# Overlap of the last cross-attention store with the first feed-forward tile loads: residual and x2 buffers and their semaphores moved to the outer scope

A Trainium2 kernel in raw Bass, reviewed for correctness before it was run.

## The reference

~~~python
import numpy as np
import jax
import jax.numpy as jnp
def _softmax(x, axis=-1):
    return jax.nn.softmax(x, axis=axis)
def _gelu(x):
    return jax.nn.gelu(x, approximate=True)
def _silu(x):
    return jax.nn.silu(x)
def _sigmoid(x):
    return jax.nn.sigmoid(x)
def _layernorm(x, axis=-1, eps=1e-05):
    m = jnp.mean(x, axis=axis, keepdims=True)
    v = jnp.var(x, axis=axis, keepdims=True)
    return (x - m) / jnp.sqrt(v + eps)
def _scatter_add(tgt, idx, src, axis=0):
    return tgt.at[idx].add(src)
def _segment_sum(src, seg, n):
    return jax.ops.segment_sum(src, seg, n)
kernel_name = 'mk_decoder_postln_d1_seqx_r2_d5f379'
def setup_inputs(seed: int=0):
    np.random.seed(seed)
    _w = jnp.asarray
    def _rec_inputs():
        import jax
        import jax.numpy as jnp
        _rk = jax.random.key(seed)
        x = -0.0002928 + 1 * jax.random.normal(jax.random.fold_in(_rk, 1), (2, 2048, 512), jnp.float32)
        _lenS = 2048 - jax.random.randint(jax.random.fold_in(_rk, 7), (2,), 0, max(1, 2048 // 4) + 1, jnp.int32)
        _lenS2 = 77 - jax.random.randint(jax.random.fold_in(_rk, 8), (2,), 0, max(1, 77 // 4) + 1, jnp.int32)
        _ctx_1024P = jax.random.normal(jax.random.fold_in(_rk, 11), (2, 16, 512), jnp.float32)
        _ctx_1024c = jax.random.dirichlet(jax.random.fold_in(_rk, 511), 0.3 * jnp.ones((16,), jnp.float32), (2, 77))
        _ctx_1024t = jnp.einsum('bsk,bkd->bsd', _ctx_1024c, _ctx_1024P)
        _ctx_1024t = _ctx_1024t * jax.lax.rsqrt(jnp.mean(jnp.square(_ctx_1024t)) + 1e-12) * 0.953939
        ctx_1024 = -1.39393e-06 + 0.999914 * (_ctx_1024t + 0.3 * jax.random.normal(jax.random.fold_in(_rk, 611), (2, 77, 512), jnp.float32))
        _validS = jnp.arange(2048)[None, :] < _lenS[:, None]
        _validS2 = jnp.arange(77)[None, :] < _lenS2[:, None]
        _causal = jnp.tril(jnp.ones((2048, 2048), dtype=bool))
        mask_BxSxS2_ik1 = jnp.where(jnp.broadcast_to(_validS2[:, None, :], (2, 2048, 77)), 1, 0).astype(jnp.int32)
        return (x, ctx_1024, mask_BxSxS2_ik1)
    x, ctx_1024, mask_BxSxS2_ik1 = _rec_inputs()
    def _L0_attn_setup():
        import jax, jax.numpy as jnp
        import numpy as np
        D_MODEL = 512
        N_HEADS = 16
        TREE_DEPTH = 5
        B, T = (2, 512)
        key = jax.random.key(seed)
        k1, k2, k3, k4 = jax.random.split(key, 4)
        sc = 1.0 / np.sqrt(D_MODEL)
        return {'x': jax.random.normal(k1, (B, T, D_MODEL), dtype=jnp.float32), 'Wp': jax.random.normal(k2, (D_MODEL, N_HEADS * TREE_DEPTH), dtype=jnp.float32) * sc, 'bp': jnp.zeros((N_HEADS * TREE_DEPTH,), dtype=jnp.float32), 'Wv': jax.random.normal(k3, (D_MODEL, D_MODEL), dtype=jnp.float32) * sc, 'Wo': jax.random.normal(k4, (D_MODEL, D_MODEL), dtype=jnp.float32) * sc}
    _L0_attn_all = _L0_attn_setup()
    _L0_attn_in = {k: v for k, v in _L0_attn_all.items() if k in ('Wp', 'bp', 'Wv', 'Wo')}
    del _L0_attn_all
    def _L0_xattn_setup():
        import jax, jax.numpy as jnp
        import numpy as np
        B, S, D, H = (2, 1024, 512, 16)
        DK = D // H
        def _split_heads(x):
            b, s, _ = x.shape
            return x.reshape(b, s, H, DK).transpose(0, 2, 1, 3)
        key = jax.random.key(seed)
        ks = jax.random.split(key, 13)
        scale = 1.0 / np.sqrt(D)
        return {'query': jax.random.normal(ks[0], (B, S, D), jnp.float32), 'key': jax.random.normal(ks[1], (B, S, D), jnp.float32), 'value': jax.random.normal(ks[2], (B, S, D), jnp.float32), 'mask': jax.random.randint(ks[3], (B, S, S), 0, 2, jnp.int32), 'Wq': jax.random.normal(ks[4], (D, D), jnp.float32) * scale, 'bq': jnp.zeros((D,), jnp.float32), 'Wk': jax.random.normal(ks[5], (D, D), jnp.float32) * scale, 'bk': jnp.zeros((D,), jnp.float32), 'Wv': jax.random.normal(ks[6], (D, D), jnp.float32) * scale, 'bv': jnp.zeros((D,), jnp.float32), 'Wo': jax.random.normal(ks[7], (D, D), jnp.float32) * scale, 'bo': jnp.zeros((D,), jnp.float32)}
    _L0_xattn_all = _L0_xattn_setup()
    _L0_xattn_in = {k: v for k, v in _L0_xattn_all.items() if k in ('Wq', 'bq', 'Wk', 'bk', 'Wv', 'bv', 'Wo', 'bo')}
    del _L0_xattn_all
    def _L0_ffn_setup():
        import jax, jax.numpy as jnp
        import numpy as np
        HIDDEN = 512
        INNER = 2048
        def _weight_quant(w):
            scale = 1.0 / jnp.clip(jnp.mean(jnp.abs(w)), 1e-05)
            wq = jnp.clip(jnp.round(w * scale), -1.0, 1.0) / scale
            return w + jax.lax.stop_gradient(wq - w)
        def _act_quant(x):
            scale = 127.0 / jnp.clip(jnp.max(jnp.abs(x), axis=-1, keepdims=True), 1e-05)
            xq = jnp.clip(jnp.round(x * scale), -128.0, 127.0) / scale
            return x + jax.lax.stop_gradient(xq - x)
        def _bitlinear(x, w):
            return jnp.einsum('bsi,oi->bso', _act_quant(x), _weight_quant(w))
        key = jax.random.key(seed)
        k0, k1, k2, k3 = jax.random.split(key, 4)
        x = jax.random.normal(k0, (4, 1024, HIDDEN), dtype=jnp.float32)
        w_gate = jax.random.normal(k1, (INNER, HIDDEN), dtype=jnp.float32) / np.sqrt(HIDDEN)
        w_up = jax.random.normal(k2, (INNER, HIDDEN), dtype=jnp.float32) / np.sqrt(HIDDEN)
        w_down = jax.random.normal(k3, (HIDDEN, INNER), dtype=jnp.float32) / np.sqrt(INNER)
        return {'x': x, 'w_gate': w_gate, 'w_up': w_up, 'w_down': w_down}
    _L0_ffn_all = _L0_ffn_setup()
    _L0_ffn_in = {k: v for k, v in _L0_ffn_all.items() if k in ('w_gate', 'w_up', 'w_down')}
    del _L0_ffn_all
    return {'x': x, 'ctx_1024': ctx_1024, 'mask_BxSxS2_ik1': mask_BxSxS2_ik1, 'L0_attn_Wp': _L0_attn_in['Wp'], 'L0_attn_bp': _L0_attn_in['bp'], 'L0_attn_Wv': _L0_attn_in['Wv'], 'L0_attn_Wo': _L0_attn_in['Wo'], 'L0_xattn_Wq': _L0_xattn_in['Wq'], 'L0_xattn_bq': _L0_xattn_in['bq'], 'L0_xattn_Wk': _L0_xattn_in['Wk'], 'L0_xattn_bk': _L0_xattn_in['bk'], 'L0_xattn_Wv': _L0_xattn_in['Wv'], 'L0_xattn_bv': _L0_xattn_in['bv'], 'L0_xattn_Wo': _L0_xattn_in['Wo'], 'L0_xattn_bo': _L0_xattn_in['bo'], 'L0_ffn_w_gate': _L0_ffn_in['w_gate'], 'L0_ffn_w_up': _L0_ffn_in['w_up'], 'L0_ffn_w_down': _L0_ffn_in['w_down']}
def reference(x, ctx_1024, mask_BxSxS2_ik1, L0_attn_Wp, L0_attn_bp, L0_attn_Wv, L0_attn_Wo, L0_xattn_Wq, L0_xattn_bq, L0_xattn_Wk, L0_xattn_bk, L0_xattn_Wv, L0_xattn_bv, L0_xattn_Wo, L0_xattn_bo, L0_ffn_w_gate, L0_ffn_w_up, L0_ffn_w_down):
    import jax
    import jax.numpy as jnp
    def _L0_attn_ref(x, Wp, bp, Wv, Wo):
        import jax, jax.numpy as jnp
        import numpy as np
        D_MODEL = 512
        N_HEADS = 16
        TREE_DEPTH = 5
        B, T = (2, 512)
        Bc, Tc, d = x.shape
        H, Dt = (N_HEADS, TREE_DEPTH)
        dh = d // H
        paths = jax.nn.sigmoid(x @ Wp + bp).reshape(Bc, Tc, H, Dt).transpose(0, 2, 1, 3)
        pq = paths[:, :, :, None, :]
        pk = paths[:, :, None, :, :]
        agree = pq * pk + (1.0 - pq) * (1.0 - pk)
        sim = jnp.cumprod(agree, axis=-1).sum(axis=-1) / Dt
        causal_mask = jnp.triu(jnp.ones((Tc, Tc), dtype=bool), k=1)
        sim = jnp.where(causal_mask[None, None], -jnp.inf, sim)
        attn = jax.nn.softmax(sim, axis=-1)
        V = (x @ Wv).reshape(Bc, Tc, H, dh).transpose(0, 2, 1, 3)
        ctx = jnp.einsum('bhqk,bhkd->bhqd', attn, V)
        ctx = ctx.transpose(0, 2, 1, 3).reshape(Bc, Tc, d)
        return ctx @ Wo
    def _L0_xattn_ref(query, key, value, mask, Wq, bq, Wk, bk, Wv, bv, Wo, bo):
        import jax, jax.numpy as jnp
        import numpy as np
        B, S, D, H = (2, 1024, 512, 16)
        DK = D // H
        def _split_heads(x):
            b, s, _ = x.shape
            return x.reshape(b, s, H, DK).transpose(0, 2, 1, 3)
        q = _split_heads(query @ Wq + bq)
        k = _split_heads(key @ Wk + bk)
        v = _split_heads(value @ Wv + bv)
        scores = jnp.einsum('bhqd,bhkd->bhqk', q, k) / jnp.sqrt(jnp.float32(DK))
        scores = jnp.where(mask[:, None, :, :] == 0, jnp.float32(-1000000000.0), scores)
        p_attn = jax.nn.softmax(scores, axis=-1)
        x = jnp.einsum('bhqk,bhkd->bhqd', p_attn, v)
        x = x.transpose(0, 2, 1, 3).reshape(query.shape[0], -1, D)
        return x @ Wo + bo
    def _L0_ffn_ref(x, w_gate, w_up, w_down):
        import jax, jax.numpy as jnp
        import numpy as np
        HIDDEN = 512
        INNER = 2048
        def _weight_quant(w):
            scale = 1.0 / jnp.clip(jnp.mean(jnp.abs(w)), 1e-05)
            wq = jnp.clip(jnp.round(w * scale), -1.0, 1.0) / scale
            return w + jax.lax.stop_gradient(wq - w)
        def _act_quant(x):
            scale = 127.0 / jnp.clip(jnp.max(jnp.abs(x), axis=-1, keepdims=True), 1e-05)
            xq = jnp.clip(jnp.round(x * scale), -128.0, 127.0) / scale
            return x + jax.lax.stop_gradient(xq - x)
        def _bitlinear(x, w):
            return jnp.einsum('bsi,oi->bso', _act_quant(x), _weight_quant(w))
        gate = jax.nn.silu(_bitlinear(x, w_gate))
        up = _bitlinear(x, w_up)
        return _bitlinear(gate * up, w_down)
    x = _layernorm(x + _L0_attn_ref(x, L0_attn_Wp, L0_attn_bp, L0_attn_Wv, L0_attn_Wo), axis=-1)
    x = _layernorm(x + _L0_xattn_ref(x, ctx_1024, ctx_1024, mask_BxSxS2_ik1, L0_xattn_Wq, L0_xattn_bq, L0_xattn_Wk, L0_xattn_bk, L0_xattn_Wv, L0_xattn_bv, L0_xattn_Wo, L0_xattn_bo), axis=-1)
    x = _layernorm(x + _L0_ffn_ref(x, L0_ffn_w_gate, L0_ffn_w_up, L0_ffn_w_down), axis=-1)
    return x
_drawn_inputs = setup_inputs
def setup_inputs(seed=0):
    import zlib
    import numpy as np
    out = dict(_drawn_inputs(seed))
    spreads = {'L0_attn_bp': (0.0, 0.8),
     'L0_xattn_bq': (0.0, 0.358),
     'L0_xattn_bk': (0.0, 0.8),
     'L0_xattn_bv': (0.0, 0.1),
     'L0_xattn_bo': (0.0, 0.1)}
    factors = {'L0_attn_Wp': 8.0}
    for name, (base, spread) in spreads.items():
        noise = np.random.default_rng([zlib.crc32(name.encode()), seed]).standard_normal(out[name].shape)
        drawn = base * np.exp(spread * noise) if base else spread * noise
        out[name] = jnp.asarray(drawn.astype(out[name].dtype))
    for name, factor in factors.items():
        out[name] = (out[name] * factor).astype(out[name].dtype)
    return out
~~~

## The kernel before

This version passed the check below.

Parts that the change does not touch are left out, as marked.

~~~python
from contextlib import ExitStack
import concourse.bass as bass
from concourse import mybir
ACT = mybir.ActivationFunctionType
ALU = mybir.AluOpType
AX_X = mybir.AxisListType.X
F32 = mybir.dt.float32
F16 = mybir.dt.float16
BF16 = mybir.dt.bfloat16
I32 = mybir.dt.int32
P = 128
D = 512
H = 16
DH = D // H
DEPTH = 5
NF = 2**DEPTH
CH = 512
NT = CH // P
ND = D // P
QUADS = H // 4
EPS = 1e-5
ROUND = 1.5 * 2.0**23
MASKED = -1e9 * 32.0**0.5
HUGE = 2.0**100
CAUSAL = -30000.0
class Steps:
    def __init__(self, sem, per=1):
        self.sem, self.per = sem, per
    def start(self, eng):
        eng.sem_inc(self.sem, 2 * self.per)
    def part(self, item, n):
        return item * self.per + (2 * self.per + n)
    def done(self, item):
        return self.part(item, self.per)
    def done_two_before(self, item):
        return self.part(item, -self.per)
# ... lines 37 to 52 left out
def build(nc, x, ctx, mask, Wp, bp, Wv, Wo, Wq, bq, Wk, bk, Wv2, bv, Wo2, bo, w_gate, w_up, w_down, out):
    B, S, _ = x.shape
    S2 = ctx.shape[1]
    INNER = w_gate.shape[0]
    core = Core()
    core.B, core.S, core.S2, core.INNER = B, S, S2, INNER
    with ExitStack() as stack:
        core.psum = stack.enter_context(nc.psum_tensor("psum", [P, 8, 512], F32))
        def sb(name, shape, dt=F32):
            return stack.enter_context(nc.sbuf_tensor(name, shape, dt))
# ... lines 63 to 74 left out
        def scratch(name, shape, dt=F32):
            return nc.dram_tensor(name, shape, dt, kind="Internal").ap()
        core.feat_d = scratch("feat_d", [B * H, 2, NF, S], F16)
        core.v_d = scratch("v_d", [B * QUADS, S, P])
        core.ctxT_d = scratch("ctxT_d", [B * QUADS, P, S])
        core.x2_d = scratch("x2_d", [B * S, D])
        constants(nc, core)
        features_and_values(nc, core, x, Wp, bp, Wv, (ctx, Wk, bk, Wv2, bv), (w_gate, w_up, w_down))
        core.xw = {n: sb(f"xw_{n}", [P, ND, D]) for n in ("o", "q", "o2")}
        core.bq_col = sb("bq_col", [P, ND])
        core.bo_all = sb("bo_all", [P, D])
        core.tree_cT = sb("tree_ctxT", [P, ND, CH])
        core.tree_cT_loaded = stack.enter_context(nc.semaphore("tree_ctxT_loaded"))
        core.xw_loaded = stack.enter_context(nc.semaphore("xw_loaded"))
        tree_attention(nc, core, Wo, Wq, bq, Wo2, bo)
        cross_attention(nc, core, x, mask)
        feed_forward(nc, core, out)
def constants(nc, core):
    with ExitStack() as stack:
        made = stack.enter_context(nc.semaphore("constants_made"))
        block = stack.enter_context(nc.Block())
        @block.gpsimd
        def _(pool):
            pool.memset(core.identity[:], 0.0).then_inc(made, 1)
            pool.memset(core.causal[:], 0.0).then_inc(made, 1)
            pool.memset(core.ones[:], 1.0).then_inc(made, 1)
            pool.memset(core.minus_half[:], -0.5).then_inc(made, 1)
            pool.memset(core.eps[:], EPS).then_inc(made, 1)
            pool.memset(core.idle[:], 0.0).then_inc(made, 1)
            pool.wait_ge(made, 6)
            pool.affine_select(out=core.identity[:], in_=core.identity[:], compare_op=ALU.not_equal, fill=1.0,
# ... lines 106 to 114 left out
def cross_keys_values(nc, core, ctx, Wk, bk, Wv2, bv, load_next):
    B, S2 = core.B, core.S2
    keyT, value = core.xkeyT, core.xvalue
    with ExitStack() as stack:
        def sb(name, shape, dt=F32):
            return stack.enter_context(nc.sbuf_tensor(name, shape, dt))
        def sem(name):
            return stack.enter_context(nc.semaphore(name))
# ... lines 123 to 132 left out
        def _(sp):
            sp.dma_start(wk[:], Wk.rearrange("(d p) n -> p d n", p=P)).then_inc(loaded, 16)
            sp.dma_start(wv[:], Wv2.rearrange("(d p) n -> p d n", p=P)).then_inc(loaded, 16)
            sp.dma_start(cs[:], ctx.rearrange("b s d -> s b d")).then_inc(loaded, 16)
            with nc.allow_non_contiguous_dma(reason="one bias to a partition"):
                sp.dma_start(bk_col[:], bk.rearrange("(m p) -> p m", p=P)).then_inc(loaded, 16)
            sp.dma_start(bv_all[:], bv.rearrange("(a n) -> a n", a=1).broadcast_to([P, D])).then_inc(loaded, 16)
            load_next(sp)
        @block.tensor
        def _(pe):
            pe.wait_ge(loaded, 80)
            for b in range(B):
                for d in range(ND):
# ... lines 146 to 160 left out
        def _(dve):
# ... lines 162 to 167 left out
            dve.wait_ge(cleared, B)
            dve.wait_ge(loaded, 80)
            for m in range(QUADS):
                dve.wait_ge(made, m + 1)
# ... lines 172 to 181 left out
def features_and_values(nc, core, x, Wp, bp, Wv, cross, weights):
    B, S = core.B, core.S
    BLOCKS = core.INNER * D // P // P
    QB = BLOCKS // NT
    STEPS = S // CH
    NZ = H * DEPTH
    HALF = (D + NZ) // 2
    with ExitStack() as stack:
        def sb(name, shape, dt=F32):
            return stack.enter_context(nc.sbuf_tensor(name, shape, dt))
        def sem(name):
            return stack.enter_context(nc.semaphore(name))
# ... lines 194 to 199 left out
        def load_x(sp, b, i):
            sp.dma_start(xs[b][:], x[b].rearrange("(i t p) d -> i p t d", t=NT, p=P)[i]).then_inc(x_loaded[b], 16)
        def first_loads(sp):
            sp.dma_start(w_vz[:, :, 0:D], Wv.rearrange("(d p) n -> p d n", p=P)).then_inc(w_loaded, 16)
# ... lines 204 to 241 left out
        TURN, VZ, FT = (0, 1), ((2, 3), (4, 5)), (6, 7)
# ... lines 243 to 255 left out
        def _(sp):
            stored.start(sp)
            def load(k, b, i):
                sp.wait_ge(x_turned.sem, x_turned.done_two_before(k))
                load_x(sp, b, i)
            def store(k, b, i):
                sp.wait_ge(v_kept.sem, v_kept.done(k))
                sp.wait_ge(z_kept.sem, z_kept.done(k))
# ... lines 264 to 278 left out
        def _(pe):
# ... lines 280 to 324 left out
            def turn_features(k, b, i, sums, ternaries):
                pe.wait_ge(split.sem, split.done(k))
                if ternaries is None:
                    pe.wait_ge(t_kept.sem, t_kept.part(i if sums is not None else STEPS - 1, 0))
                else:
                    pe.wait_ge(t_kept.sem, t_kept.part(ternaries, NT - 1))
# ... lines 331 to 350 left out
        def _(act):
# ... lines 352 to 363 left out
            def keep_v(k, b, t):
                act.wait_ge(vz_made.sem, vz_made.part(k, t + 1))
                if t == 0:
                    act.wait_ge(stored.sem, stored.done_two_before(k))
                nc.scalar.activation(vs[b][:, t, 0:HALF], bank[VZ[t % 2][0]][:, 0:HALF],
                                     ACT.Copy).then_inc(v_kept.sem, 1)
# ... lines 370 to 378 left out
            def main(k, b, i, sums, ternaries):
                keep_xT(k, b, 0)
                for t in range(1, NT):
                    keep_xT(k, b, t)
                    keep_v(k, b, t - 1)
                    if ternaries is not None:
                        round_weight(ternaries, t - 1)
                        if t >= 2:
                            keep_ternary(ternaries, t - 2)
                keep_v(k, b, NT - 1)
                if ternaries is not None:
                    round_weight(ternaries, NT - 1)
                    keep_ternary(ternaries, NT - 2)
                act.wait_ge(z_kept.sem, z_kept.done(k))
                nc.scalar.activation(zs[b][:], zs[b][:], ACT.Tanh, scale=0.5).then_inc(tanh_done.sem, 1)
            def keep_features(k, b, i, sums, ternaries):
                act.wait_ge(stored.sem, stored.part(k, 0))
                for t in range(NT):
                    act.wait_ge(f_turned.sem, f_turned.part(k, t + 1))
                    nc.scalar.activation(featT[:, :, t * P:(t + 1) * P],
                                         bank[FT[t % 2]].bitcast(F16).rearrange("p (g q) -> p g q", q=P),
                                         ACT.Copy).then_inc(f_kept.sem, 1)
                if ternaries is not None:
                    keep_ternary(ternaries, NT - 1)
            steady = schedule(main, keep_features)
            with act.Fori(0, STEPS - 1) as i:
                steady(i)
            steady(STEPS - 1, last=True)
        @block.gpsimd
        def _(pool):
            for n, w in enumerate(weights):
                for q in range(NT):
                    if n:
                        pool.wait_ge(ternary_made.sem, ternary_made.part(n - 1, q + 1))
                    for first in range(0, QB, 4):
                        c, r = divmod(q * QB + first, w.shape[0] // P)
                        pool.dma_start(natural[q][:, first * P:(first + 4) * P].rearrange("p (r e) -> p r e", e=P),
                                       w.rearrange("(r p) (c e) -> c p r e", p=P, e=P)[c][:, r:r + 4])                            .then_inc(nat_loaded[q], 16)
        @block.vector
        def _(dve):
            z_kept.start(dve)
            split.start(dve)
            nat_summed.start(dve)
            nat_scaled.start(dve)
            ternary_made.start(dve)
            nc.vector.memset(prods[:, :, 0:1], 1.0).then_inc(const_made, 1)
            for m in range(DEPTH):
                lo = 0 if m == 0 else 2**m
                c = (2.0**-m - 2.0**-DEPTH) ** 0.5
                nc.vector.memset(coeff[:, lo:2**(m + 1)], c).then_inc(const_made, 1)
            dve.wait_ge(const_made, 1 + DEPTH)
            WLINKS = 2 + NT
            dve.wait_ge(w_loaded, 48)
            def sum_weight(n, q):
                dve.wait_ge(nat_loaded[q], n * (4 * QB) + 4 * QB)
                ins = nc.vector.tensor_reduce(row_sums[:, q:q + 1], natural[q][:], AX_X, ALU.add,
                                              apply_absolute_value=True)
# ... lines 436 to 451 left out
            def main(k, b, i, sums, ternaries):
# ... lines 453 to 455 left out
                for t in range(NT):
                    dve.wait_ge(vz_made.sem, vz_made.part(k, t + 1))
                    if t == 0:
                        dve.wait_ge(split.sem, split.done_two_before(k))
                        dve.wait_ge(stored.sem, stored.done_two_before(k))
                    nc.vector.tensor_copy(vs[b][:, t, HALF:D], bank[VZ[t % 2][1]][:, 0:D - HALF])
                    nc.vector.tensor_tensor(zs[b][:, t], bank[VZ[t % 2][1]][:, D - HALF:HALF], bp_all[:],
# ... lines 463 to 486 left out
def tree_attention(nc, core, Wo, Wq, bq, Wo2, bo):
    B, S = core.B, core.S
    ITEMS = B * QUADS
    QC = S // CH
    STEPS = [(qc, kt) for qc in range(QC) for kt in range(NT * (qc + 1))]
    GROUPS = [(qc, g) for qc in range(QC) for g in range(qc + 1)]
    with ExitStack() as stack:
        def sb(name, shape, dt=F32):
            return stack.enter_context(nc.sbuf_tensor(name, shape, dt))
        def sem(name):
            return stack.enter_context(nc.semaphore(name))
# ... lines 498 to 503 left out
        LOADS = 7
# ... lines 505 to 514 left out
        NUM, DEN = (4, 5), (6, 7)
        LAG, DEN_LAG = 1, 3
# ... lines 517 to 524 left out
        def _(sp):
            stored.start(sp)
            def load(j, c):
                sp.wait_ge(pv_done.sem, pv_done.part(j, STEPS.index((QC - 1, NT * c + NT - 1)) + 1 - len(STEPS)))
                heads = core.feat_d.rearrange("(j h) s f (c t) -> j c s f h t", h=4, t=CH)[j, c]
                for s in range(2):
                    for r in range(2):
                        lo = (2 * s + r) * NF
                        sp.dma_start(keyT[lo:lo + NF, c], heads[s]).then_inc(loaded[c], 16)
                both = core.feat_d.rearrange("(j h) s f (c t) -> j c (s f) h t", h=4, t=CH)[j, c]
                for r in range(2):
                    sp.dma_start(queryT[2 * r * NF:2 * (r + 1) * NF, c], both).then_inc(loaded[c], 16)
                sp.dma_start(value[:, c], core.v_d.rearrange("j (c t p) e -> j c p t e", t=NT, p=P)[j, c])\
                  .then_inc(loaded[c], 16)
            def store(j, c):
                sp.wait_ge(normed.sem, normed.part(j, c + 1))
                sp.dma_start(core.ctxT_d.rearrange("j p (c t) -> j c p t", t=CH)[j, c], ctxT[c % 2][:])\
# ... lines 542 to 563 left out
        def _(pe):
            for s in (scored, pv_done, den_done):
                s.start(pe)
            def scores(j, n, u):
                qc, kt = STEPS[n]
                q0 = first(qc, kt)
                if kt == 0 and u == 0:
                    pe.wait_ge(loaded[qc], (j + 1) * (16 * LOADS))
                pe.wait_ge(exped.sem, exped.part(j, 2 * n + u - 1))
                for h in (2 * u, 2 * u + 1):
# ... lines 574 to 625 left out
        def _(dve):
            summed.start(dve)
            normed.start(dve)
            CHAIN = len(GROUPS) * (NT - 2) + QC
            with dve.Fori(0, ITEMS) as j:
# ... lines 631 to 643 left out
                def normalise(qc):
                    g = sum(c + 1 for c in range(qc + 1)) - 1
                    dve.wait_ge(den_done.sem, den_done.part(j, g + 1))
                    own.link(nc.vector.reciprocal(inverse[:], psum[:, DEN[qc % 2], :]))
                    dve.wait_ge(pv_done.sem, pv_done.part(j, NT * (g + 1)))
                    dve.wait_ge(stored.sem, stored.part(j, qc - 1))
                    nc.vector.tensor_tensor(ctxT[qc % 2][:], psum[:, NUM[qc % 2], :], inverse[:],
                                            ALU.mult).then_inc(normed.sem, 1)
                for g, (qc, k) in enumerate(GROUPS):
                    sum_group(g)
                    if k == 0 and qc:
                        normalise(qc - 1)
                normalise(QC - 1)
def load_tree_context(core, sp, b, c):
    sp.dma_start(core.tree_cT[:], core.ctxT_d[b * QUADS:(b + 1) * QUADS].rearrange(
        "m p (i t) -> i p m t", t=CH)[c]).then_inc(core.tree_cT_loaded, 16)
class Course:
    def __init__(self, segments):
        self.segments = segments
        self.unrolled = [(s, turn, n, job) for s, (jobs, turns) in enumerate(segments) for turn in range(turns)
                         for n, job in enumerate(jobs)]
        self.at = {(s, turn, n): k for k, (s, turn, n, _) in enumerate(self.unrolled)}
    def run(self, eng, take):
        for s, (jobs, turns) in enumerate(self.segments):
            if turns == 1:
                for n, job in enumerate(jobs):
                    take(Here(self, s, n, 0), job)
            else:
                with eng.Fori(0, turns) as i:
                    for n, job in enumerate(jobs):
                        take(Here(self, s, n, i), job)
class Here:
    def __init__(self, course, s, n, i):
        self.course, self.s, self.n, self.i = course, s, n, i
    def each_turn(self, value_at):
        turns = self.course.segments[self.s][1]
        values = [value_at(self.course.at[self.s, turn, self.n]) for turn in range(turns)]
        if turns == 1:
            return values[0]
        grows = values[1] - values[0]
        assert values == [values[0] + grows * turn for turn in range(turns)]
        return self.i * grows + values[0]
class Signal:
    def __init__(self, sem, steps):
        self.sem, self.steps = sem, steps
    def counted(self, course, k):
        return sum(self.steps(job) for _, _, _, job in course.unrolled[:k + 1])
    def wait(self, eng, here, job):
        unrolled = here.course.unrolled
        def last(k):
            while k >= 0 and unrolled[k][3][:len(job)] != job:
                k -= 1
            return k
        first = here.course.at[here.s, 0, here.n]
        if last(first) < 0:
            return
        eng.wait_ge(self.sem, here.each_turn(lambda k: self.counted(here.course, last(k))))
def cross_attention(nc, core, x, mask):
    B, S, S2 = core.B, core.S, core.S2
    CHUNKS = S // CH
    KW = 4 * S2
    with ExitStack() as stack:
        def sb(name, shape, dt=F32):
            return stack.enter_context(nc.sbuf_tensor(name, shape, dt))
        def sem(name):
            return stack.enter_context(nc.semaphore(name))
        keyT, value = core.xkeyT, core.xvalue
        wo, wq, wo2 = (core.xw[n] for n in ("o", "q", "o2"))
        bq_col, bo_all = core.bq_col, core.bo_all
        cT = [sb(f"cT{b}", [P, ND, CH]) for b in range(B)]
        tree_cT, x_in = core.tree_cT, sb("x_in", [P, NT, D])
        mask_in = sb("mask_in", [P, NT, S2], I32)
        xs = [sb(f"res{b}", [P, NT, D]) for b in range(B)]
        xT = sb("resT", [P, ND, CH])
        qT = sb("qT", [P, QUADS, CH])
        cap = [sb(f"cap{b}", [P, NT, S2]) for b in range(B)]
        soft = [sb(f"soft{t}", [P, H, S2]) for t in range(NT)]
        top = sb("top", [P, H])
        total = sb("total", [P, H])
        inverse = [sb(f"inv{t}", [P, H, 1]) for t in range(NT)]
        softT = [sb(f"softT{n}", [S2, H * P]) for n in range(2)]
        stats = sb("ln_stats", [P, NT, 6])
        moments = [sb(f"moments{b}", [P, NT, 2]) for b in range(B)]
        rstd = [sb(f"rstd{b}", [P, NT]) for b in range(B)]
        psum = core.psum
        banks = {"scores": (0,) * NT, "softT": (0,) * NT, "weigh": (4,) * NT,
                 "out2": (5, 6, 7, 5), "out": (6, 7, 5, 6), "turn": (7, 5, 6, 7), "query": (5, 6, 7, 6)}
        WIDE = ("scores", "softT")
        BY_DVE, BY_ACT = ("out", "out2", "scores"), ("turn", "query", "softT", "weigh")
        def phase(soft_of, other, end_of_last, next_one, next_of_soft):
            s, o = soft_of, other
            out2 = [("out2", o, t) for t in range(NT)] if end_of_last is not None else [None] * NT
            end = [("norm2", o), ("store", o, end_of_last)] if end_of_last is not None else []
            first = [("out", o, t) for t in range(NT)] if next_one is not None else [None] * NT
            cap, norm1 = [("cap", o)] if any(first) else [], [("norm1", o)] if any(first) else []
            load = [("load", s, next_of_soft)] if next_of_soft is not None else []
            turned = [("turn", o, t) for t in range(NT)] + [("bias", o)] if any(first) else []
            query = [("query", o, m) for m in range(QUADS)] if any(first) else [None] * QUADS
            if next_one is None:
                return [("scores", s, 0), out2[0], ("exp", s, 0), ("scores", s, 1), out2[1], ("exp", s, 1),
                        ("invert", s, 0), ("scores", s, 2), out2[2], ("exp", s, 2), ("invert", s, 1),
                        ("scores", s, 3), out2[3], ("exp", s, 3), ("invert", s, 2), ("softT", s, 0)] + end + [
                            ("weigh", s, 0), ("softT", s, 1), ("invert", s, 3), ("out2", s, 0), ("weigh", s, 1),
                            ("softT", s, 2), ("out2", s, 1), ("weigh", s, 2), ("softT", s, 3), ("out2", s, 2),
                            ("weigh", s, 3), ("out2", s, 3), ("norm2", s), ("store", s, end_of_last)]
            jobs = [("scores", s, 0), out2[0], out2[1], ("exp", s, 0), ("invert", s, 0), ("scores", s, 1), out2[2],
                    ("softT", s, 0), out2[3], ("exp", s, 1), ("invert", s, 1), ("scores", s, 2)]
            jobs += end + cap + [("exp", s, 2), ("invert", s, 2), first[0], ("softT", s, 1), first[1], first[2],
                                 ("weigh", s, 0), first[3], ("softT", s, 2), ("weigh", s, 1)]
            jobs += load + norm1 + [("scores", s, 3)] + turned + [("weigh", s, 2)]
            jobs += [("exp", s, 3), query[0], ("invert", s, 3), query[1], ("softT", s, 3), query[2], query[3],
                     ("weigh", s, 3)]
            return [job for job in jobs if job]
        assert B == 2 and NT == 4 and QUADS == 4
        course = Course([
            ([("load", 0, 0), ("cap", 0)] + [("out", 0, t) for t in range(NT)] + [("load", 1, 0), ("norm1", 0)]
             + [("turn", 0, t) for t in range(NT)] + [("bias", 0)] + [("query", 0, m) for m in range(QUADS)], 1),
            (phase(0, 1, None, 0, 1), 1),
            (phase(1, 0, 0, 1, 1) + phase(0, 1, 0, 1, 2), CHUNKS - 2),
            (phase(1, 0, CHUNKS - 2, CHUNKS - 1, CHUNKS - 1), 1),
            (phase(0, 1, CHUNKS - 2, CHUNKS - 1, None), 1),
            (phase(1, 0, CHUNKS - 1, None, None), 1),
        ])
        def kinds(*names, by=1):
            return lambda job: by if job[0] in names else 0
        LOADS = 2
        loaded = Signal(sem("x_chunk_loaded"), kinds("load", by=16 * LOADS))
        ctx_loaded = Signal(core.tree_cT_loaded, kinds("load", by=16))
        stored = Signal(sem("x2_stored"), kinds("store", by=16))
        made = Signal(sem("x_made"), kinds(*BY_DVE, *BY_ACT))
        kept = {"dve": Signal(sem("x_kept_by_dve"), kinds(*BY_DVE)), "act": Signal(sem("x_kept_by_act"), kinds(*BY_ACT))}
        aggregated = Signal(sem("ln_aggregated"), lambda job: job[0] in ("out", "out2") and job[2] == NT - 1)
        rooted = Signal(sem("ln_rooted"), kinds("norm1", "norm2"))
        normed = Signal(sem("ln_normed"), kinds("norm1", "norm2"))
        biased = Signal(sem("residual_biased"), kinds("bias"))
        capped = Signal(sem("cap_made"), kinds("cap"))
        shifted = Signal(sem("scores_shifted"), kinds("scores"))
        exped = Signal(sem("x_exped"), kinds("exp"))
        inverted = Signal(sem("sums_inverted"), kinds("invert"))
        scaled = Signal(sem("probs_scaled"), kinds("invert"))
        dve_chain, pool_chain = sem("x_dve_chain"), sem("x_pool_chain")
        block = stack.enter_context(nc.Block())
        def bank(job):
            return psum[:, banks[job[0]][job[2]], :]
        def wait_free(eng, here, job):
            def places(j):
                first = banks[j[0]][j[2]]
                return set(range(first, first + 4)) if j[0] in WIDE else {first}
            k = here.course.at[here.s, 0, here.n] - 1
            while k >= 0:
                j = here.course.unrolled[k][3]
                if j[0] in banks and places(j) & places(job):
                    kept["dve" if j[0] in BY_DVE else "act"].wait(eng, here, j)
                    return
                k -= 1
        @block.sync
        def _(sp):
            def take(here, job):
                if job[0] not in ("load", "store"):
                    return
                b = job[1]
                c = here.i + job[2]
                if job[0] == "load":
                    kept["dve"].wait(sp, here, ("out",))
                    if (here.s, here.n) != (0, 0):
                        load_tree_context(core, sp, b, c)
                    sp.dma_start(mask_in[:], mask[b].rearrange("(i t p) k -> i p t k", t=NT, p=P)[c])\
                      .then_inc(loaded.sem, 16)
                    sp.dma_start(x_in[:], x[b].rearrange("(i t p) d -> i p t d", t=NT, p=P)[c])\
                      .then_inc(loaded.sem, 16)
                else:
                    normed.wait(sp, here, ("norm2", b))
                    sp.dma_start(core.x2_d[b * S:(b + 1) * S].rearrange("(i t p) d -> i p t d", t=NT, p=P)[c],
                                 xs[b][:]).then_inc(stored.sem, 16)
                    if here.n == len(here.course.segments[here.s][0]) - 1:
                        stored.wait(sp, here, job)
            course.run(sp, take)
        @block.tensor
        def _(pe):
            pe.wait_ge(core.xw_loaded, 80)
            def rows_times(of, t, out, w):
                for d in range(ND):
                    last = nc.tensor.matmul(out, of[:, d, t * P:(t + 1) * P], w[:, d, :],
                                            start=(d == 0), stop=(d == ND - 1))
                return last
            def take(here, job):
                kind = job[0]
                if kind not in banks:
                    return
                b, t = job[1:]
                if kind == "out":
                    ctx_loaded.wait(pe, here, ("load", b))
                elif kind == "turn":
                    normed.wait(pe, here, ("norm1", b))
# ... lines 838 to 925 left out
        LINKS = {"out": 3, "out2": 3, "norm1": NT - 1, "norm2": NT - 1, "scores": 1, "invert": 1, "cap": 1}
# ... lines 927 to 931 left out
        def _(dve):
            def take(here, job):
# ... lines 934 to 938 left out
                if kind in ("out", "out2"):
                    t = job[2]
                    if kind == "out":
                        loaded.wait(dve, here, ("load", b))
                    else:
                        biased.wait(dve, here, ("bias", b))
                    if kind == "out" and t == 0:
                        stored.wait(dve, here, ("store", b))
                    made.wait(dve, here, job)
                    nc.vector.tensor_tensor(xs[b][:, t], bank(job), (x_in if kind == "out" else xs[b])[:, t], ALU.add).then_inc(kept["dve"].sem, 1)
                    kept["dve"].wait(dve, here, job)
                    own.link(nc.vector.bn_stats(stats[:, t], xs[b][:, t]))
# ... lines 951 to 985 left out
                else:
                    loaded.wait(dve, here, ("load", b))
                    own.link(nc.vector.tensor_scalar(cap[b][:], mask_in[:], 0.0, HUGE, ALU.not_equal, ALU.mult))
                    nc.vector.tensor_scalar(cap[b][:], cap[b][:], MASKED, None, ALU.add).then_inc(capped.sem, 1)
                    capped.wait(dve, here, job)
            course.run(dve, take)
def feed_forward(nc, core, out):
    B, S, INNER = core.B, core.S, core.INNER
    TILES = B * S // P
    NI = INNER // P
    NC = INNER // CH
    with ExitStack() as stack:
        def sb(name, shape, dt=F32):
            return stack.enter_context(nc.sbuf_tensor(name, shape, dt))
        def sem(name):
            return stack.enter_context(nc.semaphore(name))
        U = 4
        gateT, upT = (core.ternaryT[:, n, :].rearrange("p (d i) -> p d i", d=ND) for n in (0, 1))
        downT = core.ternaryT[:, 2, :].rearrange("p (c d) -> p c d", d=D)
        x2 = [sb(f"x2_{n}", [P, D]) for n in range(U)]
        xr = [sb(f"xr{n}", [P, D]) for n in range(2)]
        xq = [sb(f"xq{n}", [P, D], BF16) for n in range(2)]
        xqT = [sb(f"xqT{n}", [P, ND, P], BF16) for n in range(2)]
        hid = [sb(f"hid{n}", [P, INNER]) for n in range(2)]
        hq = [sb(f"hq{n}", [P, INNER], BF16) for n in range(2)]
        hqT = [sb(f"hqT{n}", [P, NI, P], BF16) for n in range(2)]
        y = [sb(f"y{n}", [P, D]) for n in range(2)]
        xsc = [sb(f"xsc{n}", [P, 3]) for n in range(2)]
        hsc = [sb(f"hsc{n}", [P, 3]) for n in range(2)]
        dequant127 = sb("dequant127", [P, 3])
        undo = [sb(f"undo{n}", [P, 2]) for n in range(2)]
        undo_down = [sb(f"undo_down{n}", [P, 1]) for n in range(2)]
        stats = [sb(f"stats{n}", [P, 6]) for n in range(2)]
        moments = [sb(f"mom{n}", [P, 2]) for n in range(2)]
        rstd = [sb(f"rs{n}", [P, 1]) for n in range(2)]
        loaded = [sem(f"x2_loaded{n}") for n in range(U)]
        stores = sem("out_stores")
        stored = Steps(sem("y_stored"))
        x_maxed = Steps(sem("x_magnitude"))
        h_maxed = Steps(sem("h_magnitude"))
        undo_ready = Steps(sem("undo_ready"))
        undo_down_ready = Steps(sem("undo_down_ready"))
        xq_ready = Steps(sem("xq_ready"))
        xq_turned = Steps(sem("xq_turned"))
        xqT_kept = Steps(sem("xqT_kept"))
        gate_made = Steps(sem("gate_made"), NC)
        up_made = Steps(sem("up_made"), NC)
        silu_done = Steps(sem("silu_done"), NC)
        hid_done = Steps(sem("hid_done"), NC)
        h_scaled = Steps(sem("h_scale_ready"))
        h_rounded = Steps(sem("h_rounded"))
# ... lines 1037 to 1042 left out
        normed = Steps(sem("y_normed"))
        prep_chain, hid_chain, fin_chain, pool_chain = (sem(f"ff_{n}_chain") for n in ("prep", "hid", "fin", "pool"))
        psum = core.psum
        XT, GATE, UP, HT, DOWN = 0, (1, 2), (3, 4), (5, 6), 7
        block = stack.enter_context(nc.Block())
        def tiles(eng, slot):
            def peeled(t):
                slot(t, t, 0, *(0 <= t + ahead < TILES for ahead in (2, 1, 0, -1, -2)))
            for t in range(-2, 2):
                peeled(t)
            turns = (TILES - 4) // U
            with eng.Fori(0, turns) as i:
                for u in range(U):
                    slot(i * U + (2 + u), 2 + u, i, True, True, True, True, True)
            for t in range(2 + U * turns, TILES + 2):
                peeled(t)
        @block.sync
        def _(sp):
            stored.start(sp)
            rows = core.x2_d.rearrange("(t p) d -> t p d", p=P)
            outs = out.rearrange("b (t p) d -> (b t) p d", p=P)
            def load(t, n):
                sp.dma_start(x2[n % U][:], rows[t]).then_inc(loaded[n % U], 16)
            def store(t, n):
                sp.wait_ge(normed.sem, normed.done(t))
                sp.dma_start(outs[t], y[n % 2][:]).then_inc(stores, 16)
                sp.wait_ge(stores, (t + 1) * 16)
                sp.sem_inc(stored.sem, 1)
            def slot(t, n, i, prep, turn, hid, down, fin):
                if fin:
                    sp.wait_ge(aggregated.sem, aggregated.part(t, -1))
                if prep:
                    load(t + 2, n + 2)
                if fin:
                    store(t - 2, n - 2)
            tiles(sp, slot)
        @block.tensor
        def _(pe):
            for s in (xq_turned, gate_made, up_made, hq_turned, down_made):
                s.start(pe)
            def turn_x(t, n):
                pe.wait_ge(xq_ready.sem, xq_ready.done(t))
                pe.wait_ge(xqT_kept.sem, xqT_kept.part(t, 0))
                for d in range(ND):
                    last = nc.tensor.transpose(psum[:, XT, :].bitcast(BF16)[:, d * P:(d + 1) * P],
                                               xq[n % 2][:, d * P:(d + 1) * P], core.identityb[:])
                last.then_inc(xq_turned.sem, 1)
            def gate_up(t, n, c):
# ... lines 1091 to 1107 left out
            def down_product(t, n):
# ... lines 1109 to 1113 left out
                last.then_inc(down_made.sem, 1)
            def slot(t, n, i, prep, turn, hid, down, fin):
                for c in range(NC):
                    if hid:
# ... lines 1118 to 1126 left out
        def _(act):
# ... lines 1128 to 1147 left out
            def round_hidden(t, n):
                act.wait_ge(h_scaled.sem, h_scaled.done(t))
                nc.scalar.activation(hid[n % 2][:], hid[n % 2][:], ACT.Copy, bias=ROUND,
                                     scale=hsc[n % 2][:, 2:3]).then_inc(h_rounded.sem, 1)
            def slot(t, n, i, prep, turn, hid, down, fin):
                for c in range(NC):
                    if hid:
# ... lines 1155 to 1163 left out
        def _(pool):
# ... lines 1165 to 1179 left out
            def undo_of_hidden(t, n):
                pool.wait_ge(x_maxed.sem, x_maxed.done(t))
                nc.gpsimd.tensor_tensor(undo[n % 2][:], dequant127[:, 0:2], bc(xsc[n % 2][:, 0:1], [P, 2]),
                                        ALU.mult).then_inc(undo_ready.sem, 1)
            def slot(t, n, i, prep, turn, hid, down, fin):
                if fin:
                    normalise(t - 2, n - 2)
# ... lines 1187 to 1192 left out
        def _(dve):
# ... lines 1194 to 1202 left out
            def prepare(t, n, i):
                own = Chain(dve, prep_chain, 4, t)
                turn = (n // U + 1) if isinstance(t, int) else i + (n // U + 1)
                dve.wait_ge(loaded[n % U], turn * 16)
                dve.wait_ge(undo_ready.sem, undo_ready.done_two_before(t))
                sc = xsc[n % 2]
# ... lines 1209 to 1234 left out
            def add_residual(t, n):
                own = Chain(dve, fin_chain, 3, t)
                dve.wait_ge(undo_down_ready.sem, undo_down_ready.done(t))
                dve.wait_ge(down_made.sem, down_made.done(t))
                dve.wait_ge(stored.sem, stored.done_two_before(t))
                own.link(nc.vector.scalar_tensor_tensor(out=y[n % 2][:], in0=psum[:, DOWN, :],
                                                        scalar=undo_down[n % 2][:, 0:1], in1=x2[n % U][:],
# ... lines 1242 to 1244 left out
                nc.vector.bn_aggr(moments[n % 2][:], stats[n % 2][:]).then_inc(aggregated.sem, 1)
            def slot(t, n, i, prep, turn, hid, down, fin):
                for c in range(NC):
                    if hid:
# ... lines 1249 to 1259 left out
_INS = ["x", "ctx_1024", "mask_BxSxS2_ik1", "L0_attn_Wp", "L0_attn_bp", "L0_attn_Wv", "L0_attn_Wo", "L0_xattn_Wq",
        "L0_xattn_bq", "L0_xattn_Wk", "L0_xattn_bk", "L0_xattn_Wv", "L0_xattn_bv", "L0_xattn_Wo", "L0_xattn_bo",
        "L0_ffn_w_gate", "L0_ffn_w_up", "L0_ffn_w_down"]
def kernel(**inputs):
# ... lines 1264 to 1268 left out
    for name in _INS:
        a = np.ascontiguousarray(inputs[name])
        arrays[f"in_{name}"] = a
        args.append(nc.dram_tensor(f"in_{name}", a.shape, mybir.dt.from_np(a.dtype), kind="ExternalInput").ap())
    shape = inputs["x"].shape
    out = nc.dram_tensor("out_x", shape, F32, kind="ExternalOutput").ap()
# ... lines 1275 to 1278 left out
~~~

## The change

The change removes the stall between cross-attention and the feed-forward phase. The residual buffers, the four x2 tile buffers and their semaphores now live across both phases. The sync engine can therefore load x2 tiles 0 and 1 before the final cross-attention store, and leave that store in flight past the end of the block. The feed-forward phase waits for all the x2 stores only in slot `t == 1`, before it needs rows outside the first stored chunk.

~~~diff
--- before.py
+++ after.py
@@ -17,8 +17,9 @@
 CH = 512
 NT = CH // P
 ND = D // P
 QUADS = H // 4
+U = 4
 EPS = 1e-5
 ROUND = 1.5 * 2.0**23
 MASKED = -1e9 * 32.0**0.5
 HUGE = 2.0**100
@@ -86,8 +87,12 @@
         core.tree_cT = sb("tree_ctxT", [P, ND, CH])
         core.tree_cT_loaded = stack.enter_context(nc.semaphore("tree_ctxT_loaded"))
         core.xw_loaded = stack.enter_context(nc.semaphore("xw_loaded"))
         tree_attention(nc, core, Wo, Wq, bq, Wo2, bo)
+        core.res = [sb(f"res{b}", [P, NT, D]) for b in range(B)]
+        core.x2_stored = stack.enter_context(nc.semaphore("x2_stored"))
+        core.x2_tiles = [sb(f"x2_{n}", [P, D]) for n in range(U)]
+        core.x2_loaded = [stack.enter_context(nc.semaphore(f"x2_loaded{n}")) for n in range(U)]
         cross_attention(nc, core, x, mask)
         feed_forward(nc, core, out)
 def constants(nc, core):
     with ExitStack() as stack:
@@ -412,9 +417,10 @@
                         pool.wait_ge(ternary_made.sem, ternary_made.part(n - 1, q + 1))
                     for first in range(0, QB, 4):
                         c, r = divmod(q * QB + first, w.shape[0] // P)
                         pool.dma_start(natural[q][:, first * P:(first + 4) * P].rearrange("p (r e) -> p r e", e=P),
-                                       w.rearrange("(r p) (c e) -> c p r e", p=P, e=P)[c][:, r:r + 4])                            .then_inc(nat_loaded[q], 16)
+                                       w.rearrange("(r p) (c e) -> c p r e", p=P, e=P)[c][:, r:r + 4])\
+                            .then_inc(nat_loaded[q], 16)
         @block.vector
         def _(dve):
             z_kept.start(dve)
             split.start(dve)
@@ -656,8 +662,11 @@
                 normalise(QC - 1)
 def load_tree_context(core, sp, b, c):
     sp.dma_start(core.tree_cT[:], core.ctxT_d[b * QUADS:(b + 1) * QUADS].rearrange(
         "m p (i t) -> i p m t", t=CH)[c]).then_inc(core.tree_cT_loaded, 16)
+def load_x2(core, sp, t, n):
+    sp.dma_start(core.x2_tiles[n % U][:], core.x2_d.rearrange("(t p) d -> t p d", p=P)[t])\
+      .then_inc(core.x2_loaded[n % U], 16)
 class Course:
     def __init__(self, segments):
         self.segments = segments
         self.unrolled = [(s, turn, n, job) for s, (jobs, turns) in enumerate(segments) for turn in range(turns)
@@ -712,9 +721,9 @@
         bq_col, bo_all = core.bq_col, core.bo_all
         cT = [sb(f"cT{b}", [P, ND, CH]) for b in range(B)]
         tree_cT, x_in = core.tree_cT, sb("x_in", [P, NT, D])
         mask_in = sb("mask_in", [P, NT, S2], I32)
-        xs = [sb(f"res{b}", [P, NT, D]) for b in range(B)]
+        xs = core.res
         xT = sb("resT", [P, ND, CH])
         qT = sb("qT", [P, QUADS, CH])
         cap = [sb(f"cap{b}", [P, NT, S2]) for b in range(B)]
         soft = [sb(f"soft{t}", [P, H, S2]) for t in range(NT)]
@@ -763,14 +772,15 @@
             (phase(1, 0, CHUNKS - 2, CHUNKS - 1, CHUNKS - 1), 1),
             (phase(0, 1, CHUNKS - 2, CHUNKS - 1, None), 1),
             (phase(1, 0, CHUNKS - 1, None, None), 1),
         ])
+        LAST = (len(course.segments) - 1, len(course.segments[-1][0]) - 1)
         def kinds(*names, by=1):
             return lambda job: by if job[0] in names else 0
         LOADS = 2
         loaded = Signal(sem("x_chunk_loaded"), kinds("load", by=16 * LOADS))
         ctx_loaded = Signal(core.tree_cT_loaded, kinds("load", by=16))
-        stored = Signal(sem("x2_stored"), kinds("store", by=16))
+        stored = Signal(core.x2_stored, kinds("store", by=16))
         made = Signal(sem("x_made"), kinds(*BY_DVE, *BY_ACT))
         kept = {"dve": Signal(sem("x_kept_by_dve"), kinds(*BY_DVE)), "act": Signal(sem("x_kept_by_act"), kinds(*BY_ACT))}
         aggregated = Signal(sem("ln_aggregated"), lambda job: job[0] in ("out", "out2") and job[2] == NT - 1)
         rooted = Signal(sem("ln_rooted"), kinds("norm1", "norm2"))
@@ -811,13 +821,15 @@
                       .then_inc(loaded.sem, 16)
                     sp.dma_start(x_in[:], x[b].rearrange("(i t p) d -> i p t d", t=NT, p=P)[c])\
                       .then_inc(loaded.sem, 16)
                 else:
+                    if (here.s, here.n) == LAST:
+                        sp.wait_ge(core.x2_stored, 16)
+                        for t in range(2):
+                            load_x2(core, sp, t, t)
                     normed.wait(sp, here, ("norm2", b))
                     sp.dma_start(core.x2_d[b * S:(b + 1) * S].rearrange("(i t p) d -> i p t d", t=NT, p=P)[c],
                                  xs[b][:]).then_inc(stored.sem, 16)
-                    if here.n == len(here.course.segments[here.s][0]) - 1:
-                        stored.wait(sp, here, job)
             course.run(sp, take)
         @block.tensor
         def _(pe):
             pe.wait_ge(core.xw_loaded, 80)
@@ -998,12 +1010,11 @@
         def sb(name, shape, dt=F32):
             return stack.enter_context(nc.sbuf_tensor(name, shape, dt))
         def sem(name):
             return stack.enter_context(nc.semaphore(name))
-        U = 4
         gateT, upT = (core.ternaryT[:, n, :].rearrange("p (d i) -> p d i", d=ND) for n in (0, 1))
         downT = core.ternaryT[:, 2, :].rearrange("p (c d) -> p c d", d=D)
-        x2 = [sb(f"x2_{n}", [P, D]) for n in range(U)]
+        x2, loaded = core.x2_tiles, core.x2_loaded
         xr = [sb(f"xr{n}", [P, D]) for n in range(2)]
         xq = [sb(f"xq{n}", [P, D], BF16) for n in range(2)]
         xqT = [sb(f"xqT{n}", [P, ND, P], BF16) for n in range(2)]
         hid = [sb(f"hid{n}", [P, INNER]) for n in range(2)]
@@ -1017,9 +1028,8 @@
         undo_down = [sb(f"undo_down{n}", [P, 1]) for n in range(2)]
         stats = [sb(f"stats{n}", [P, 6]) for n in range(2)]
         moments = [sb(f"mom{n}", [P, 2]) for n in range(2)]
         rstd = [sb(f"rs{n}", [P, 1]) for n in range(2)]
-        loaded = [sem(f"x2_loaded{n}") for n in range(U)]
         stores = sem("out_stores")
         stored = Steps(sem("y_stored"))
         x_maxed = Steps(sem("x_magnitude"))
         h_maxed = Steps(sem("h_magnitude"))
@@ -1058,22 +1068,21 @@
                 peeled(t)
         @block.sync
         def _(sp):
             stored.start(sp)
-            rows = core.x2_d.rearrange("(t p) d -> t p d", p=P)
             outs = out.rearrange("b (t p) d -> (b t) p d", p=P)
-            def load(t, n):
-                sp.dma_start(x2[n % U][:], rows[t]).then_inc(loaded[n % U], 16)
             def store(t, n):
                 sp.wait_ge(normed.sem, normed.done(t))
                 sp.dma_start(outs[t], y[n % 2][:]).then_inc(stores, 16)
                 sp.wait_ge(stores, (t + 1) * 16)
                 sp.sem_inc(stored.sem, 1)
             def slot(t, n, i, prep, turn, hid, down, fin):
                 if fin:
                     sp.wait_ge(aggregated.sem, aggregated.part(t, -1))
-                if prep:
-                    load(t + 2, n + 2)
+                if isinstance(t, int) and t == 1:
+                    sp.wait_ge(core.x2_stored, 16 * core.B * (core.S // CH))
+                if prep and not (isinstance(t, int) and t < 0):
+                    load_x2(core, sp, t + 2, n + 2)
                 if fin:
                     store(t - 2, n - 2)
             tiles(sp, slot)
         @block.tensor
~~~

## The check

The check is the build for the chip, then a run in the instruction-level simulator with its race detector on. The run must end, and the outputs must be finite and agree with the reference within bounds. The ways it can end:

A. it passes
B. a data race: two accesses to the same memory (SBUF, PSUM or DRAM) that nothing orders, a PSUM bank conflict among them
C. a semaphore race: a wait that different increments can meet, or an increment or clear that is not ordered with a wait and can change what the wait sees
D. deadlock or hang: instructions wait on each other for ever, whether the build finds the cycle, the simulator stops, or the run times out
E. NaN or inf turns up in an output or on the way
F. wrong values: finite, but they differ from the reference by more than the check allows
G. a read of memory that was never written or still holds another tile's data, or an access out of bounds
H. the build refuses the kernel: no space, an operand or instruction that the hardware rules do not allow, or a check of the builder such as low-precision accumulation
I. the chip stops the program with an error

## The review, before the run

**x2_d in DRAM, write before read.** With S = 2048 and CH = 512, CHUNKS is 4. The stores run (0,0), (1,0), (0,1), (1,1) in the looped segment, then (0,2), (1,2), (0,3), (1,3). That is 8 stores, or 128 on `x2_stored`.

The early wait is `sp.wait_ge(core.x2_stored, 16)`. The first store is b=0, c=0, which writes rows 0–511. Tiles 0 and 1 (early) and tile 2 (slot 0) read rows 0–383, inside that chunk. Slot 1 waits for `16 * core.B * (core.S // CH)` = 128 before it loads tile 3. Every later load follows that wait in SP order. The stores possibly still in flight before it are (0,3), rows 1536–2047, and (1,3), rows 3584–4095. Both are disjoint from rows 0–383.

**Can another store meet the wait for 16?** This is the most doubtful semaphore question, because several DMAs share `x2_stored`. After each of the first six stores, DVE runs `stored.wait(dve, here, ("store", b))` before the next `out` of that batch. Store k+1 is issued only after `normed.wait`, whose norm2 depends on later DVE work. Stores 1 to 6 are therefore strictly ordered, and only store 1 can bring the count to 16.

At the last job the count is already at least 96 by the same chain, with only store 7 possibly in flight. Stores 7 and 8 may overlap, but the wait for 128 needs both. The old final wait had the same form.

**LAST.** The final segment is the `next_one is None` list, which ends in `("store", s, end_of_last)`. `(here.s, here.n) == LAST` therefore matches exactly that store, and its branch runs once.

**res buffers.** Store 8 reads `xs[1]` after the cross-attention block may have ended. `xs = core.res` is now allocated in `build`, so no feed-forward buffer overlays it. Feed-forward never writes it.

**x2 tiles.** They are allocated before cross-attention and nothing there touches them, so the early loads cannot overwrite live data. DVE still waits `loaded[n % U]` for `turn * 16`. Tiles 0 and 1 give 16 each on their own semaphores. Loads at t = -2 and -1 are skipped, so nothing is loaded twice. For t >= 2 the reuse of a slot is still guarded by `aggregated.part(t, -1)` = t+1, which is tile t-2. Tiles 2 and 3 are first uses.

**Fori.** Inside the loop `t` is an expression, not an int. Both `isinstance` tests are then false, so the load runs and the 128 wait is not repeated.

**Semaphore lifetime.** `x2_stored` and `x2_loaded` outlive the blocks in which they are incremented. DMAs in flight across a block already occur with `tree_cT_loaded`.

**Hang.** The wait for 16 is already met when it is reached. The wait for 128 depends only on stores already issued. No cycle is possible.

**Space, the place that deserves the least trust.** Cross-attention now also holds 8 KiB of x2 tiles. Its own buffers plus res come to about 97,700 bytes per partition: cT 16,384, x_in 8,192, res 16,384, xT and qT 16,384, soft 19,712, softT 16,384, and mask, cap and small tiles. `xw`, `bo_all` and `tree_cT` add about 34,800. The hidden persistent tensors are an estimate of 65,000 to 69,000: ternaryT 49,152 if bf16, the cross keys about 9,900, the values about 4,100, and the constants.

With the extra 8,192 the total is about 206,000 to 210,000. The Trainium skill's SBUF page gives roughly 208 KiB usable, or 212,992 bytes. It fits, with a few KiB to spare. Feed-forward gains 16 KiB for res but stays near 167 KiB.

**Names, shapes, numerics.** `U` is now global with the same value, and `rows` and `load` have no remaining visible users. The tensor names stay unique. The tile access pattern is the old one. No arithmetic changes, and the split `.then_inc(nat_loaded[q], 16)` line is only formatting.

Chances: A 86%, B 4%, C 3%, D 1%, E 0.5%, F 1%, G 1%, H 3%, I 0.5%.

Forecast: A

## The result

The version passed the check.

## Which parts matter

Each of these was run through the same check:

- the change without its part at lines 1021 to 1075 (from `loaded = [sem(f"x2_loaded{n}") for n in range(U)]`) of the kernel before: was refused by the build ("AssertionError: semaphore name "x2_loaded0" already allocated /   line 1286, in kernel: build(nc, *args, out) /   line 96, in build: feed_forward(nc, core, out)")

## Why

The version passed. The run with a part left out settles one point: a semaphore name must not be allocated twice while both are live. The rest is read from the code.

**Early reads of x2_d.** Eight stores are issued. The first covers batch 0, chunk 0, rows 0–511. At the last job SP runs `sp.wait_ge(core.x2_stored, 16)` and loads tiles 0 and 1, rows 0–255. Slot 0 adds tile 2, up to row 383. All lie inside the first store.

**Which store can satisfy that wait.** Six DVE waits, `stored.wait(dve, here, ("store", b))` before an `out` with t = 0, reach 16, 32, 48, 64, 80 and 96. A later store waits for a `norm2` that needs DVE work beyond the preceding wait. So store 1 alone can bring the count to 16, and the count is at least 96 when SP reaches its wait. A threshold of 16 would be ambiguous if the first stores could overlap.

**The remaining rows.** Stores 7 and 8 write rows 1536–2047 and 3584–4095, which are tiles 12–15 and 28–31. Slot 1 waits for `16 * core.B * (core.S // CH)`, or 128, the full sum of eight increments. No partial mix of the two stores reaches it.

Tile 3 ends at row 511, so the wait could have come at least one slot later by row numbers. But slot 2 is the first trip of the `Fori`, where `t` is no int and the test is false. Slot 1 is therefore the last peeled slot before rows beyond the first chunk. Without the wait, no wait on `x2_stored` orders the loads of tiles 12–15 and 28–31 after the stores that write them (not run).

**Load counts.** Tiles 0 and 1 used to be loaded at t = -2 and -1; `not (isinstance(t, int) and t < 0)` now skips those slots. If the early loads stayed and the skip were missing, `loaded[0]` would reach 32 before tile 4 had landed, and 32 is what DVE waits for on tile 4 (not run).

**Reuse of a tile slot.** For t >= 2, `aggregated.part(t, -1)` is t + 1, the value reached when the `bn_aggr` of tile t-2, which follows its read of x2, is done. Tile t+2 then overwrites that slot.

**Lifetime.** The last store reads `xs[1]` with no wait at the end of the block. `core.res` and `core.x2_stored` are allocated in `build`, so feed-forward cannot be given the same bytes or semaphore. Left in `cross_attention`'s own stack, the buffer could have been handed out while the store still read it (not run).

**The part left out.** Without the part at lines 1021 to 1075 the build stopped with "semaphore name "x2_loaded0" already allocated", raised in `feed_forward`. Allocating the semaphores outside under the same names requires removing the inner allocation. That build stopped too early to test the wait for 128 or the skipped loads.

**Not settled.** The build found room, but how much is left is not shown. No run tested the removal of either wait. The lines that implement `norm2` are left out above, so its dependence on DVE rests on the visible `aggregated` and `normed` signals.

## On a chip

No run on a chip is shown, and neither is the time saved by the overlap. The Trainium skill's page "DMA: Bandwidth & Descriptors" warns that DMAs in flight on one semaphore can meet a partial count together; by the code, the wait for 16 is guarded by ordered stores and the wait for 128 needs every increment.

## The review in hindsight

The forecast of A was right. The deciding step was asking "Can another store meet the wait for 16?" and answering it with DVE's wait before the next chunk's first `out` of the same batch, together with the row ranges of the two stores still in flight.

One check was incomplete. The review wrote "The tensor names stay unique" and did not say the same of semaphore names, yet the only run with a part left out was refused over exactly such a name. The diff did show both inner allocations going, `sem("x2_stored")` and `loaded = [sem(f"x2_loaded{n}") for n in range(U)]`.

The review also placed the least trust in space and could only estimate it, since the persistent tensors are in lines left out above. The build shows that the kernel fits; it does not confirm the figure. The review did not remark that slot 1 is the last slot with an integer `t` before the loop, which is why a wait under that integer test has to stand there or earlier.

## What to carry to other kernels

When a change lets a DMA run past the end of a phase, check that its buffer and semaphore belong to a scope that outlives it, and that the old inner allocation of the same name is gone; here a leftover one stopped the build. For each wait on a semaphore shared by several DMAs, ask which completions can produce that count: a partial count is ambiguous where a later DMA on the semaphore can be in flight before the earlier ones finish, while the full sum needs every increment, provided nothing else adds to the semaphore. When loads move ahead of a loop, count them against the slots that used to issue them.
